# A change to a kernel

A Trainium2 kernel in raw Bass. Each change is traced through the code before it is run; then its result is given, and at the end why.

## The inputs

The reference program's inputs, by name, type and shape:

~~~text
x: float32 [8, 256, 128]
ctx_1024: float32 [8, 256, 128]
mask_BxS2_bf1: bool [8, 256]
L0_attn_w_qkv: float32 [128, 384]
L0_attn_w_out: float32 [128, 128]
L0_xattn_Wq: float32 [128, 128]
L0_xattn_bq: float32 [128]
L0_xattn_Wk: float32 [128, 128]
L0_xattn_bk: float32 [128]
L0_xattn_Wv: float32 [128, 128]
L0_xattn_bv: float32 [128]
L0_xattn_Wo: float32 [128, 128]
L0_xattn_bo: float32 [128]
L0_ffn_w1: float32 [512, 128]
L0_ffn_conv_w: float32 [512, 1, 3]
L0_ffn_conv_b: float32 [512]
L0_ffn_w2: float32 [128, 512]
~~~

## The kernel

This version passes the check below. Parts that the changes do not touch are left out, as marked.

~~~python
from contextlib import ExitStack
import concourse.bass as bass
from concourse import mybir
F32 = mybir.dt.float32
BF16 = mybir.dt.bfloat16
U32 = mybir.dt.uint32
ACT = mybir.ActivationFunctionType
ALU = mybir.AluOpType
AX = mybir.AxisListType
P = 128
B, S, D = 8, 256, 128
TPB = S // P
H, HD = 16, 8
W = 64
CH = S // W
FH = 512
NB = FH // P
PAIRS = H // 2
SLOT = 64
MROW = 48
SETS = H // 4
VW = 32
# ... lines 23 to 31 left out
def decoder_kernel(nc, x, ctx_in, w_qkv, w_out, wq, bq, wk, bk, wv, bv, wo, bo, w1, conv_w, conv_b, w2, mask_in, out):
    with ExitStack() as ctx:
        def sb(name, shape, dt=F32):
            return ctx.enter_context(nc.sbuf_tensor(name, shape, dt))
        def sem(name):
            return ctx.enter_context(nc.semaphore(name))
# ... lines 38 to 40 left out
        identf = sb("identf", [P, P])
        identb = sb("identb", [P, P], BF16)
        ones = sb("ones", [P, P])
        half = sb("half", [P, TPB])
        mask_q = sb("mask_q", [P, TPB, P], BF16)
        mask_k = sb("mask_k", [P, 2, W], BF16)
        wqkv_sb = sb("wqkv_sb", [P, 3 * D])
# ... lines 48 to 54 stand in the diff
        w1_sb = sb("w1_sb", [P, NB, D])
        w2_sb = sb("w2_sb", [P, FH])
# ... lines 57 to 61 left out
        wsc = sb("wsc", [P, 2])
        winv = sb("winv", [P, 2])
# ... lines 64 to 70 stand in the diff
        o_sb = sb("o_sb", [P, 2, 512])
        o_tok = sb("o_tok", [P, TPB, D])
        rden = sb("rden", [P, TPB, H])
        oT = sb("oT", [P, S])
# ... lines 75 to 80 left out
        xn = sb("xn", [P, 2, TPB, D])
        xc = sb("xc", [P, 2, TPB, D])
        eps = sb("eps", [P, TPB])
        cst = sb("cst", [P, 2, TPB, D])
        xnT = sb("xnT", [P, 2, W + S])
        cT = sb("cT", [P, 2, S])
        high = sb("high", [P, 2, TPB * H, HD], BF16)
        rest = sb("rest", [P, 2, TPB * H, HD])
        def bank(n, dt=F32):
            return ps[:, n, :] if dt is F32 else ps[:, n, :].bitcast(dt)
        def tile_at(buf, b, t):
            return buf[:, bass.ds(TPB * b + t, 1), :].rearrange("p a d -> p (a d)")
        x_in = [sem(f"x_in{i}") for i in range(2)]
        c_in, w_in, f_in, m_in = sem("c_in"), sem("w_in"), sem("f_in"), sem("m_in")
        s_cst, s_pc, s_dc = sem("constants_made"), sem("setup_pool"), sem("setup_vector")
# ... lines 96 to 102 stand in the diff
                    sp.dma_start(X[:, n * i:n * (i + 1), :],
                                 x.rearrange("b (t p) d -> p (b t) d", p=P)[:, n * i:n * (i + 1), :]).then_inc(x_in[i], 16)
                sp.dma_start(wqkv_sb[:], w_qkv).then_inc(w_in, 16)
# ... lines 106 to 115 stand in the diff
                act.dma_start(cwb[:], conv_w.rearrange("(a c) o k -> a (c o k)", a=1).to_broadcast([P, FH * 3])).then_inc(f_in, 16)
                with nc.allow_non_contiguous_dma(reason="512 biases, once"):
# ... lines 118 to 124 stand in the diff
                    n_pc[0] += 1
                    ins.then_inc(s_pc, 1)
                    g.wait_ge(s_pc, n_pc[0])
# ... lines 128 to 138 left out
                link(nc.gpsimd.memset(mask_q[0:W, 0, 0:W], MASKED))
                link(nc.gpsimd.memset(mask_k[0:W, 0, :], MASKED))
                link(nc.gpsimd.tensor_copy(identb[:], identf[:]))
# ... lines 142 to 152 stand in the diff
                    n_dc[0] += 1
                    ins.then_inc(s_dc, 1)
                    v.wait_ge(s_dc, n_dc[0])
                nc.vector.memset(q_stack[:], 0.0).then_inc(s_dc, 1)
                nc.vector.memset(KT[:], 0.0).then_inc(s_dc, 1)
# ... lines 158 to 173 left out
                for i, w in enumerate((w1f, w2_sb[:])):
                    link(nc.vector.tensor_scalar(wabs[:, i, :], w, winv[:, i:i + 1], ROUND, ALU.mult, ALU.add))
                    link(nc.vector.tensor_scalar(wabs[:, i, :], wabs[:, i, :], ROUND, 1.0, ALU.subtract, ALU.min))
                    if i == 0:
                        link(nc.vector.tensor_scalar(wabs[:, i, :], wabs[:, i, :], -1.0, wsc[:, i:i + 1], ALU.max, ALU.mult))
# ... lines 179 to 193 stand in the diff
                last.then_inc(s_wps, 1)
                pe.wait_ge(s_dc, 10)
                nc.tensor.matmul(bank(1)[:, 0:2], ones[:], wsum[:], start=True, stop=True).then_inc(s_sum, 1)
                pe.wait_ge(s_f, 1)
                nc.tensor.transpose(bank(1)[:, P:P + B * TPB], mask_f[:], identf[0:B * TPB, 0:B * TPB]).then_inc(s_wps, 1)
# ... lines 199 to 209 left out
        def attention(cross):
            NS = 8 if cross else CH
            NM = 16 if cross else 8
            n = "c_" if cross else "l_"
            stats1, stats = sem(n + "bn_stats"), sem(n + "stats")
            pool_ln, normed = sem(n + "rstd_steps"), sem(n + "normed")
# ... lines 216 to 222 stand in the diff
            s_ps, s_exp = sem(n + "scores"), sem(n + "probs")
            pv_ps, o_done = sem(n + "pv"), sem(n + "o_copied")
            ot_ps, rden_done, o_norm = sem(n + "o_turned"), sem(n + "rden"), sem(n + "o_normed")
            oT_ps, oT_sb = sem(n + "oT_turned"), sem(n + "oT")
            y_ps, y_done = sem(n + "y"), sem(n + "residual")
            def ring(stage, dt=F32):
                return bank(RING[stage % 2], dt)
            def heads(ap):
                return ap.rearrange("p (g c) -> p g c", c=HD)
            def pe_program(pe):
                def x_turn(b, p, free):
                    pe.wait_ge(normed, b + 1)
# ... lines 235 to 259 stand in the diff
                        pe.wait_ge(s_, v_)
                    if i == 0:
                        pe.wait_ge(highs, 2 * b + 2)
                        pe.wait_ge(mid_done, 2 * b + 2)
                        pe.wait_ge(low_done, 2 * b + 2)
                    src = (q_stack, k_stack)[i % 2]
                    t = i // 2
                    for pr in range(PAIRS):
                        g = t * H + 2 * pr
                        last = nc.tensor.transpose(ring(i, BF16)[:, pr * P:(pr + 1) * P],
                                                   src[:, g:g + 2, :].rearrange("p g c -> p (g c)"), identb[:])
                    last.then_inc(st_ps, 1)
                def v_project(b, p, free):
                    for s_, v_ in free:
# ... lines 274 to 283 stand in the diff
                                                    wqkv_sb[:, 2 * D:3 * D], start=True, stop=True)
# ... lines 285 to 291 stand in the diff
                        pe.wait_ge(m_max, NM * b + i - 1)
                    if cross:
# ... lines 294 to 301 stand in the diff
                                         start=True, stop=False, skip_group_check=True)
                        for u in range(4):
                            pr = pr0 + u
                            for cc in range(2):
# ... lines 306 to 313 stand in the diff
                    pe.wait_ge(m_max, NM * b + NM)
                    for s_, v_ in free:
                        pe.wait_ge(s_, v_)
                    for t in range(TPB):
                        last = nc.tensor.transpose(ring(13, BF16)[0:H, t * P:(t + 1) * P], negm[:, t, :], identb[:])
                    last.then_inc(mT_ps, 1)
                def scores(b, p, g):
                    if g == 0:
# ... lines 322 to 350 stand in the diff
                        pe.wait_ge(s_exp, NS * b + 2 * i + 2)
                        for t in range(TPB):
                            for r in range(4):
# ... lines 354 to 360 stand in the diff
                        for st in range(SETS):
                            for r in range(4):
# ... lines 363 to 369 stand in the diff
                    pe.wait_ge(o_done, 2 * b + 2)
                    for s_, v_ in free:
                        pe.wait_ge(s_, v_)
                    for st in range(SETS):
                        if cross:
                            src = o_sb[:, st // 2, (st % 2) * S + t * P:(st % 2) * S + (t + 1) * P]
                        else:
                            src = o_sb[:, t, st * P:(st + 1) * P]
                        last = nc.tensor.transpose(ring(5 + t)[:, st * P:(st + 1) * P], src, identf[:])
                    last.then_inc(ot_ps, 1)
                def oT_turn(b, free):
# ... lines 381 to 383 left out
                    for t in range(TPB):
                        last = nc.tensor.transpose(ring(7)[:, t * P:(t + 1) * P], o_tok[:, t, :], identf[:])
                    last.then_inc(oT_ps, 1)
                def project(b, free):
# ... lines 388 to 411 stand in the diff
                        o_turn(b - 1, 1, [(v_sb, b + 2)] if nxt else [])
                    m = 0
                    def maxes(count):
                        nonlocal m
                        if nxt:
                            for _ in range(count):
# ... lines 418 to 427 stand in the diff
                    if cross:
# ... lines 429 to 466 stand in the diff
                    step(2 * k + 2, 0, True, True)
                step(B - 1, 1, True, False)
# ... lines 469 to 472 left out
            def act_program(act):
                def x_copy(b, p):
                    act.wait_ge(xT_ps, b + 1)
# ... lines 476 to 494 stand in the diff
                        act.wait_ge(pv_ps, 4 * (b - 1))
                    nw = TPB if cross else CH
                    nc.scalar.copy(V[:, p, 0:nw, :, 0:HD], ring(4)[:, 0:nw * D].rearrange("p (w h c) -> p w h c", w=nw, c=HD)).then_inc(v_sb, 1)
                def exp(b, g):
                    act.wait_ge(s_ps, NS * b + g + 1)
                    if not (isinstance(b, int) and b == 0):
                        act.wait_ge(pv_ps, 4 * (b - 1) + (g // 2 if cross else g) + 1)
                    k = 2 * (g % 2)
                    nc.scalar.activation(probs[:, g, :], ps[:, k:k + 2, :].rearrange("p a n -> p (a n)"), ACT.Exp,
                                         scale=SCALE).then_inc(s_exp, 1)
                def o_copy(b, i):
# ... lines 506 to 512 stand in the diff
                        act.wait_ge(m_row, 32 * b)
                    nc.scalar.copy(mT[:], ring(13, BF16)[0:H, 0:S]).then_inc(mT_sb, 1)
                def oT_copy(b):
                    act.wait_ge(oT_ps, b + 1)
                    nc.scalar.copy(oT[:], ring(7)[:, 0:S]).then_inc(oT_sb, 1)
                def step(b, p, fin, nxt):
# ... lines 519 to 526 left out
                    if cross:
                        exp(b, 2)
                    if fin:
# ... lines 530 to 549 stand in the diff
                q_copy(0, 0, 1)
                v_copy(0, 0)
# ... lines 552 to 560 left out
            def vec_program(v):
# ... lines 562 to 568 left out
                        nc.vector.bn_aggr(mv[:, p, t, :], bnst[:, p, t, :]).then_inc(stats, 1)
                def rest_make(b):
# ... lines 571 to 577 stand in the diff
                        v.wait_ge(st_ps, 4 * b)
# ... lines 579 to 584 stand in the diff
                        v.wait_ge(s_ps, NS * (b - 1))
                    nc.vector.tensor_copy(KT[:, p, :, W + t * P:W + (t + 1) * P],
                                          ring(2 * t + 1, BF16).rearrange("p (r s) -> p r s", s=P)).then_inc(kT_sb, 1)
                def max_take(b, i):
                    v.wait_ge(m_ps, NM * b + i + 1)
                    if i == 0 and not (isinstance(b, int) and b == 0):
                        v.wait_ge(mT_ps, b)
                    if cross:
                        t, j, pr0 = i % 2, i // 2 % 2, 2 * (i // 4)
                        o = negm[:, t, j * PAIRS + pr0:j * PAIRS + pr0 + 2]
                        src = bank(4 + i % 2).rearrange("p (r s) -> p r s", r=2)
                    else:
                        t, j, pr0 = i // 4, i // 2 % 2, 4 * (i % 2)
                        o = negm[:, t, j * PAIRS + pr0:j * PAIRS + pr0 + 4]
                        src = bank(4 + i % 2).rearrange("p (r s) -> p r s", r=4)
                    nc.vector.tensor_reduce(o, src, AX.X, ALU.max, negate=True).then_inc(m_max, 1)
                def norm(b, t):
                    v.wait_ge(ot_ps, 2 * b + t + 1)
                    src = ring(5 + t).rearrange("p (h c) -> p h c", c=VW)
                    nc.vector.reciprocal(rden[:, t, :], src[:, :, HD]).then_inc(rden_done, 1)
                    v.wait_ge(rden_done, 2 * b + t + 1)
                    nc.vector.tensor_tensor(heads(o_tok[:, t, :]), src[:, :, 0:HD],
                                            rden[:, t, :].unsqueeze(2).to_broadcast([P, H, HD]), ALU.mult).then_inc(o_norm, 1)
                def residual(b):
                    v.wait_ge(y_ps, b + 1)
                    dst = X[:, bass.ds(TPB * b, TPB), :]
                    nc.vector.tensor_tensor(dst, ring(8)[:, 0:TPB * D].rearrange("p (t d) -> p t d", t=TPB), dst,
                                            ALU.add).then_inc(y_done, 1)
                def step(b, p, fin, nxt):
# ... lines 614 to 641 stand in the diff
                    max_take(0, i)
# ... lines 643 to 697 left out
            def sync_program(sp):
# ... lines 699 to 705 stand in the diff
                with sp.Fori(0, (B - 2) // 2) as k:
# ... lines 707 to 731 stand in the diff
        attention(True)
        xs = sb("xs", [P, 2, TPB, D])
# ... lines 734 to 745 left out
        stats1, stats, pool_ln, normed = sem("f_bn_stats"), sem("f_stats"), sem("f_rstd_steps"), sem("f_normed")
        x_steps, x_scaled, xq_steps, x_quant = sem("f_x_max_steps"), sem("f_x_scales"), sem("f_xq_steps"), sem("f_x_quantised")
        xT_ps, xT_sb, up_ps, act_done = sem("f_x_turned"), sem("f_xT"), sem("f_up"), sem("f_silu")
        ab_steps, ab_ps, h_steps, h_scaled = sem("f_abs_steps"), sem("f_abs_turned"), sem("f_h_max_steps"), sem("f_h_scales")
        sp_ps, hv_done, hq_done = sem("f_scales_spread"), sem("f_h_scaled"), sem("f_h_quantised")
        down_ps, o_ready, padded = sem("f_down"), sem("f_out_ready"), sem("f_padded")
        o_sent = [sem(f"f_out_sent{i}") for i in range(2)]
# ... lines 753 to 759 stand in the diff
                    if not early(b, 1):
                        pe.wait_ge(xT_sb, b)
                    for t in range(TPB):
                        last = nc.tensor.transpose(bank(4)[:, t * P:(t + 1) * P], xs[:, p, t, :], identf[:])
                    last.then_inc(xT_ps, 1)
# ... lines 765 to 813 left out
                with pe.Fori(0, (B - 2) // 2) as k:
# ... lines 815 to 821 stand in the diff
                    if early(b, 1):
                        act.wait_ge(padded, 1)
                    if not early(b, 2):
                        act.wait_ge(up_ps, 2 * (b - 1))
                    nc.scalar.copy(xqT[:, p, 1:S + 1], bank(4)[:, 0:S]).then_inc(xT_sb, 1)
# ... lines 827 to 838 left out
                with act.Fori(0, (B - 2) // 2) as k:
                    silu(2 * k + 2, 0)
# ... lines 841 to 847 stand in the diff
                        v.wait_ge(normed, b - 1)
# ... lines 849 to 913 left out
                nc.vector.memset(xqT[:, :, S + 1:S + 2], 0.0).then_inc(padded, 1)
# ... lines 915 to 919 left out
                with v.Fori(0, (B - 2) // 2) as k:
# ... lines 921 to 927 stand in the diff
                    if not early(b, 2):
                        g.wait_ge(x_scaled, b - 1)
                    nc.gpsimd.tensor_tensor(ve[:, p, :], mv[:, p, :, 1], eps[:], ALU.add).then_inc(pool_ln, 1)
                    g.wait_ge(pool_ln, 3 * b + 1)
                    nc.gpsimd.tensor_tensor(rstd[:, p, :], ve[:, p, :], half[:], ALU.pow).then_inc(pool_ln, 1)
                    nc.gpsimd.tensor_tensor(xc[:, p], X[:, bass.ds(TPB * b, TPB), :],
                                            mv[:, p, :, 0:1].to_broadcast([P, TPB, D]), ALU.subtract).then_inc(pool_ln, 1)
# ... lines 935 to 948 left out
                normalise(2, 0)
# ... lines 950 to 956 stand in the diff
                    sp.dma_start(out.rearrange("b (t p) d -> p (b t) d", p=P)[:, bass.ds(TPB * b, TPB), :],
                                 ob[:, p]).then_inc(o_sent[p], 16)
                sp.sem_inc(o_sent[1], 16)
# ... lines 960 to 983 left out
~~~

## The check

Each version is built for the chip and then run in the instruction-level simulator with its race detector on. The run must end, and the outputs must be finite and agree with the reference within bounds. A version can fail by a data race, a semaphore race, a deadlock, NaN or inf, wrong values, a read of memory that it has not written, or a refusal by the build. The simulator fills memory that was never written with NaN and refuses most reads of bytes that still belong to an earlier tile. The race detector takes semaphore waits and drains, with what follows from them, as order. Queue order serves between TensorE's matmuls and transposes, except in the row-tile case below; on another engine it does not order a compute instruction's write after an earlier compute instruction's read, whatever the distance. It also counts as data races, when nothing orders them, two engines on one PSUM bank and 32-partition quadrant, reads included; two matmuls from different row tiles of one tiling mode into one bank and quadrant; and two Pool instructions in which different Q7 cores both read or both write the same 16 partitions, the cores being counted from each operand's start partition. A wait on an engine's compute instruction covers its earlier compute instructions. Most reads of SBUF or PSUM bytes last written under another tensor's name are refused, padding included.

## Change 1, to the kernel above

~~~diff
--- before.py
+++ after.py
@@ -48,7 +48,11 @@
         wout_sb = sb("wout_sb", [P, D])
         wraw = sb("wraw", [P, 4, D])
         wT = sb("wT", [P, 4, D])
-        brow = sb("brow", [1, 4, D])
+        brow = sb("brow", [P, 4, D])
+        brest = sb("brest", [P, 4, D])
+        bpart = sb("bpart", [P, 3, 4, D], BF16)
+        bias3 = sb("bias3", [P, 4, D], BF16)
+        onesb = sb("onesb", [P, P], BF16)
         mask_i = sb("mask_i", [B * TPB, P], mybir.dt.uint8)
         mask_f = sb("mask_f", [B * TPB, P])
         mask_t = sb("mask_t", [P, (B + 1) * TPB])
@@ -64,7 +68,7 @@
         wabs = sb("wabs", [P, 2, FH])
         q_stack = sb("q_stack", [P, TPB * H, SLOT], BF16)
         k_stack = sb("k_stack", [P, TPB * H, SLOT], BF16)
-        QT = sb("QT", [P, 2, PAIRS, S], BF16)
+        QT = sb("QT", [P, 2, PAIRS, 2, S], BF16)
         KT = sb("KT", [P, 2, PAIRS, W + S], BF16)
         V = sb("V", [P, 2, CH, H, VW])
         probs = sb("probs", [P, 8, 1024])
@@ -96,7 +100,7 @@
         s_wps, s_wT = sem("weights_turned"), sem("weights_copied")
         s_sum, s_f = sem("abs_summed"), sem("ffn_weights")
         with nc.Block() as block:
-            @block.sync
+            block.sync
             def _(sp):
                 for i in range(2):
                     n = B * TPB // 2
@@ -106,10 +110,10 @@
                 sp.dma_start(wout_sb[:], w_out).then_inc(w_in, 16)
                 for i, (m, v) in enumerate(((wq, bq), (wk, bk), (wv, bv), (wo, bo))):
                     sp.dma_start(wraw[:, i, :], m).then_inc(w_in, 16)
-                    sp.dma_start(brow[:, i, :], v.rearrange("(a d) -> a d", a=1)).then_inc(w_in, 16)
+                    sp.dma_start(brow[:, i, :], v.rearrange("(a d) -> a d", a=1).to_broadcast([P, D])).then_inc(w_in, 16)
                 sp.dma_start(CTX[:, 0:B * TPB, :], ctx_in.rearrange("b (t p) d -> p (b t) d", p=P)).then_inc(c_in, 16)
                 sp.dma_start(mask_i[:], mask_in.rearrange("b (t p) -> (b t) p", p=P)).then_inc(m_in, 16)
-            @block.scalar
+            block.scalar
             def _(act):
                 act.dma_start(w1_sb[:], w1.rearrange("(n p) d -> p n d", p=P)).then_inc(f_in, 16)
                 act.dma_start(w2_sb[:], w2).then_inc(f_in, 16)
@@ -118,7 +122,7 @@
                     act.dma_start(cb_sb[:], conv_b.rearrange("(n p) -> p n", p=P)).then_inc(f_in, 16)
                 act.wait_ge(s_wps, 1)
                 nc.scalar.copy(wT[:].rearrange("p n d -> p (n d)"), bank(0)).then_inc(s_wT, 1)
-            @block.gpsimd
+            block.gpsimd
             def _(g):
                 n_pc = [0]
                 def link(ins):
@@ -142,11 +146,13 @@
                 link(nc.gpsimd.memset(half[:], -0.5))
                 link(nc.gpsimd.memset(eps[:], EPS))
                 link(nc.gpsimd.memset(ones[:], 1.0))
+                link(nc.gpsimd.memset(onesb[:], 1.0))
+                link(nc.gpsimd.memset(QT[:], 0.0))
                 link(nc.gpsimd.memset(xnT[:], 0.0))
                 link(nc.gpsimd.memset(X[:, B * TPB:, :], 1.0))
                 link(nc.gpsimd.memset(CTX[:, B * TPB:, :], 1.0))
                 link(nc.gpsimd.memset(mask_t[:, B * TPB:], 0.0))
-            @block.vector
+            block.vector
             def _(v):
                 n_dc = [0]
                 def link(ins):
@@ -179,15 +185,25 @@
                     else:
                         link(nc.vector.tensor_scalar(wabs[:, i, :], wabs[:, i, :], -1.0, None, ALU.max))
                 v.sem_inc(s_f, 1)
+                v.wait_ge(s_pc, 19)
+                v.wait_ge(w_in, 160)
+                link(nc.vector.tensor_copy(bpart[:, 0], brow[:]))
+                link(nc.vector.tensor_tensor(brest[:], brow[:], bpart[:, 0], ALU.subtract))
+                link(nc.vector.tensor_copy(bpart[:, 1], brest[:]))
+                link(nc.vector.tensor_tensor(bpart[:, 2], brest[:], bpart[:, 1], ALU.subtract))
+                link(nc.vector.tensor_scalar(bias3[:], bpart[:, 0], identf[:, 0:1], None, ALU.mult))
+                for i in (1, 2):
+                    link(nc.vector.scalar_tensor_tensor(out=bias3[:], in0=bpart[:, i], scalar=identf[:, i:i + 1],
+                                                        in1=bias3[:], op0=ALU.mult, op1=ALU.add))
                 v.wait_ge(s_wps, 4)
                 link(nc.vector.tensor_copy(mask_t[:, 0:B * TPB], bank(1)[:, P:P + B * TPB]))
                 taps = cwb[:].rearrange("p (c k) -> p k c", k=3)
                 for k in range(3):
                     link(nc.vector.tensor_tensor(tapw[:, k, :], bank(2), taps[:, k, :], ALU.mult))
                 link(nc.vector.tensor_copy(w2T[:].rearrange("p n d -> p (n d)"), bank(3)))
-            @block.tensor
+            block.tensor
             def _(pe):
-                pe.wait_ge(s_pc, 17)
+                pe.wait_ge(s_pc, 19)
                 pe.wait_ge(w_in, 160)
                 for i in range(4):
                     last = nc.tensor.transpose(bank(0)[:, i * D:(i + 1) * D], wraw[:, i, :], identf[:])
@@ -216,7 +232,7 @@
             xT_ps, xT_sb = sem(n + "x_turned"), sem(n + "xT")
             qk_ps, high_done, rest_done = sem(n + "qk_projected"), sem(n + "high"), sem(n + "rest")
             mid_done, low_done, highs = sem(n + "mid"), sem(n + "low"), sem(n + "high_stacked")
-            st_ps, qT_sb, kT_sb = sem(n + "stack_turned"), sem(n + "qT"), sem(n + "kT")
+            st_ps, qT_even, qT_odd, kT_sb = sem(n + "stack_turned"), sem(n + "qT_even"), sem(n + "qT_odd"), sem(n + "kT")
             v_ps, v_sb = sem(n + "v_projected"), sem(n + "v_copied")
             m_ps, m_max = sem(n + "max_scores"), sem(n + "maxima")
             mT_ps, mT_sb, m_row = sem(n + "max_turned"), sem(n + "max_copied"), sem(n + "max_rows")
@@ -235,25 +251,24 @@
                     for s_, v_ in free:
                         pe.wait_ge(s_, v_)
                     for t in range(TPB):
-                        last = nc.tensor.transpose(ring(10)[:, t * P:(t + 1) * P], xn[:, p, t, :], identf[:])
+                        last = nc.tensor.transpose(ring(9)[:, t * P:(t + 1) * P], xn[:, p, t, :], identf[:])
                     if cross:
                         for t in range(TPB):
-                            last = nc.tensor.transpose(ring(10)[:, S + t * P:S + (t + 1) * P], cst[:, p, t, :], identf[:])
+                            last = nc.tensor.transpose(ring(9)[:, S + t * P:S + (t + 1) * P], cst[:, p, t, :], identf[:])
                     last.then_inc(xT_ps, 1)
                 def qk_project(b, p, free):
                     pe.wait_ge(xT_sb, b + 1)
                     for s_, v_ in free:
                         pe.wait_ge(s_, v_)
+                    if cross:
+                        nc.tensor.matmul(ring(10), onesb[:], bias3[:, 0:2, :].unsqueeze(2).to_broadcast([P, 2, TPB, D]),
+                                         start=True, stop=False, skip_group_check=True)
                     for i in range(2):
                         for t in range(TPB):
-                            o = ring(11)[:, (i * TPB + t) * D:(i * TPB + t + 1) * D]
-                            if cross:
-                                src = (xnT[:, p, W + t * P:W + (t + 1) * P], cT[:, p, t * P:(t + 1) * P])[i]
-                                nc.tensor.matmul(o, src, wT[:, i, :], start=True, stop=False)
-                                last = nc.tensor.matmul(o, ones[0:1, :], brow[:, i, :], start=False, stop=True)
-                            else:
-                                last = nc.tensor.matmul(o, xnT[:, p, W + t * P:W + (t + 1) * P],
-                                                        wqkv_sb[:, i * D:(i + 1) * D], start=True, stop=True)
+                            src = cT[:, p, t * P:(t + 1) * P] if cross and i == 1 else xnT[:, p, W + t * P:W + (t + 1) * P]
+                            last = nc.tensor.matmul(ring(10)[:, (i * TPB + t) * D:(i * TPB + t + 1) * D], src,
+                                                    wT[:, i, :] if cross else wqkv_sb[:, i * D:(i + 1) * D],
+                                                    start=not cross, stop=True, skip_group_check=cross)
                     last.then_inc(qk_ps, 1)
                 def stack_turn(b, p, i, free):
                     for s_, v_ in free:
@@ -274,10 +289,11 @@
                         pe.wait_ge(s_, v_)
                     pe.wait_ge(xT_sb, b + 1)
                     if cross:
+                        nc.tensor.matmul(ring(4)[:, 0:TPB * D], onesb[:], bias3[:, 2:3, :].to_broadcast([P, TPB, D]),
+                                         start=True, stop=False, skip_group_check=True)
                         for t in range(TPB):
-                            o = ring(4)[:, t * D:(t + 1) * D]
-                            nc.tensor.matmul(o, cT[:, p, t * P:(t + 1) * P], wT[:, 2, :], start=True, stop=False)
-                            last = nc.tensor.matmul(o, ones[0:1, :], brow[:, 2, :], start=False, stop=True)
+                            last = nc.tensor.matmul(ring(4)[:, t * D:(t + 1) * D], cT[:, p, t * P:(t + 1) * P],
+                                                    wT[:, 2, :], start=False, stop=True, skip_group_check=True)
                     else:
                         for c in range(CH):
                             last = nc.tensor.matmul(ring(4)[:, c * D:(c + 1) * D], xnT[:, p, W * c:W * c + P],
@@ -285,7 +301,8 @@
                     last.then_inc(v_ps, 1)
                 def max_scores(b, p, i):
                     if i == 0:
-                        pe.wait_ge(qT_sb, 2 * b + 2)
+                        pe.wait_ge(qT_even, 2 * b + 2)
+                        pe.wait_ge(qT_odd, 2 * b + 2)
                         pe.wait_ge(kT_sb, 2 * b + 2)
                     mb = bank(4 + i % 2)
                     if not (isinstance(b, int) and b == 0 and i < 2):
@@ -294,8 +311,8 @@
                         t, j, pr0 = i % 2, i // 2 % 2, 2 * (i // 4)
                         for u in range(2):
                             pr = pr0 + u
-                            last = nc.tensor.matmul(mb[:, u * S:(u + 1) * S], QT[64 * j:64 * j + 64, p, pr, t * P:(t + 1) * P],
-                                                    KT[64 * j:64 * j + 64, p, pr, W:W + S], start=True, stop=True)
+                            last = nc.tensor.matmul(mb[:, u * S:(u + 1) * S], QT[:, p, pr, j, t * P:(t + 1) * P],
+                                                    KT[:, p, pr, W:W + S], start=True, stop=True)
                     else:
                         t, j, pr0 = i // 4, i // 2 % 2, 4 * (i % 2)
                         nc.tensor.matmul(mb, identb[:], mask_q[:, t:t + 1, :].to_broadcast([P, 4, P]),
@@ -306,8 +323,8 @@
                                 k0 = W * (2 * t + cc)
                                 last = nc.tensor.matmul(
                                     mb[W * cc:W * cc + W, u * P:(u + 1) * P],
-                                    QT[64 * j:64 * j + 32, p, pr, k0:k0 + W],
-                                    KT[64 * j:64 * j + 32, p, pr, k0:k0 + P],
+                                    QT[:, p, pr, j, k0:k0 + W],
+                                    KT[:, p, pr, k0:k0 + P],
                                     start=False, stop=(u == 3), skip_group_check=True)
                     last.then_inc(m_ps, 1)
                 def max_turn(b, p, free):
@@ -322,29 +339,26 @@
                         pe.wait_ge(m_row, 32 * b + 32)
                     if not (isinstance(b, int) and b == 0 and g < 2):
                         pe.wait_ge(s_exp, NS * b + g - 1)
-                    for half_ in range(2):
-                        o = bank(2 * (g % 2) + half_)
+                    for i in range(2):
+                        o = bank(2 * (g % 2) + i)
                         if cross:
-                            for t in range(TPB):
-                                last = nc.tensor.matmul(o[:, t * S:(t + 1) * S],
-                                                        KT[64 * half_:64 * half_ + 64, p, g, W + t * P:W + (t + 1) * P],
-                                                        QT[64 * half_:64 * half_ + 64, p, g, :],
-                                                        start=True, stop=True)
+                            last = nc.tensor.matmul(o, KT[:, p, g, W + i * P:W + (i + 1) * P], QT[:, p, g, :, :],
+                                                    start=True, stop=True)
                         else:
                             nc.tensor.matmul(o, identb[:], mask_k[:, min(g, 1):min(g, 1) + 1, :].to_broadcast([P, 8, W]),
                                              start=True, stop=False, skip_group_check=True)
-                            for u in range(8):
-                                r = 64 * half_
-                                last = nc.tensor.matmul(o[:, u * W:(u + 1) * W],
-                                                        KT[r:r + 64, p, u, W * g:W * g + P],
-                                                        QT[r:r + 64, p, u, W * g:W * g + W],
-                                                        start=False, stop=(u == 7), skip_group_check=True)
+                            for u in range(4):
+                                pr = 4 * i + u
+                                last = nc.tensor.matmul(o[:, u * 2 * W:(u + 1) * 2 * W],
+                                                        KT[:, p, pr, W * g:W * g + P],
+                                                        QT[:, p, pr, :, W * g:W * g + W],
+                                                        start=False, stop=(u == 3), skip_group_check=True)
                     last.then_inc(s_ps, 1)
                 def pv(b, p, i, free):
                     if i % 2 == 0:
                         for s_, v_ in free:
                             pe.wait_ge(s_, v_)
-                    o = ring(9 if i < 2 else 12)
+                    o = ring(11 if i < 2 else 12)
                     if i == 0:
                         pe.wait_ge(v_sb, b + 1)
                     if cross:
@@ -354,7 +368,7 @@
                                 h = 4 * i + r
                                 last = nc.tensor.matmul(o[32 * r:32 * r + 32, (i % 2) * S:(i % 2) * S + S],
                                                         V[:, p, t, h, :],
-                                                        probs[:, h // 2, (h % 2) * 512 + t * S:(h % 2) * 512 + (t + 1) * S],
+                                                        probs[:, h // 2, t * 512 + (h % 2) * S:t * 512 + (h % 2 + 1) * S],
                                                         start=(t == 0), stop=(t == 1), skip_group_check=True)
                     else:
                         pe.wait_ge(s_exp, NS * b + i + 1)
@@ -363,7 +377,7 @@
                                 h = 4 * st + r
                                 c0 = st * P + (i % 2) * W
                                 last = nc.tensor.matmul(o[32 * r:32 * r + 32, c0:c0 + W], V[:, p, i, h, :],
-                                                        probs[:, i, (h % 2) * 512 + (h // 2) * W:(h % 2) * 512 + (h // 2 + 1) * W],
+                                                        probs[:, i, h * W:(h + 1) * W],
                                                         start=True, stop=True, skip_group_check=True)
                     last.then_inc(pv_ps, 1)
                 def o_turn(b, t, free):
@@ -388,24 +402,24 @@
                     pe.wait_ge(oT_sb, b + 1)
                     for s_, v_ in free:
                         pe.wait_ge(s_, v_)
-                    for t in range(TPB):
-                        o = ring(8)[:, t * D:(t + 1) * D]
-                        last = nc.tensor.matmul(o, oT[:, t * P:(t + 1) * P], wT[:, 3, :] if cross else wout_sb[:],
-                                                start=True, stop=not cross)
-                        if cross:
-                            last = nc.tensor.matmul(o, ones[0:1, :], brow[:, 3, :], start=False, stop=True)
+                    if cross:
+                        nc.tensor.matmul(ring(8)[:, 0:TPB * D], onesb[:], bias3[:, 3:4, :].to_broadcast([P, TPB, D]),
+                                         start=True, stop=False, skip_group_check=True)
+                    for t in range(TPB):
+                        last = nc.tensor.matmul(ring(8)[:, t * D:(t + 1) * D], oT[:, t * P:(t + 1) * P],
+                                                wT[:, 3, :] if cross else wout_sb[:], start=not cross, stop=True,
+                                                skip_group_check=cross)
                     last.then_inc(y_ps, 1)
                 def step(b, p, fin, nxt):
                     q = 1 - p
-                    first = isinstance(b, int) and b == 0
-                    if nxt:
-                        stack_turn(b + 1, q, 0, [(xT_sb, b + 2)] + ([] if first else [(o_done, 2 * b)]))
+                    if nxt:
+                        stack_turn(b + 1, q, 0, [(o_done, 2 * b)] if fin else [(rest_done, b + 2)])
                         stack_turn(b + 1, q, 1, [(mT_sb, b + 1)])
-                        stack_turn(b + 1, q, 2, [(qT_sb, 2 * b + 3)])
+                        stack_turn(b + 1, q, 2, [(qT_even, 2 * b + 3), (qT_odd, 2 * b + 3)])
                         stack_turn(b + 1, q, 3, [(kT_sb, 2 * b + 3)])
                     scores(b, p, 0)
                     if nxt:
-                        v_project(b + 1, q, [(qT_sb, 2 * b + 4)])
+                        v_project(b + 1, q, [(qT_even, 2 * b + 4), (qT_odd, 2 * b + 4)])
                     scores(b, p, 1)
                     if fin:
                         o_turn(b - 1, 0, [(kT_sb, 2 * b + 4)] if nxt else [(mT_sb, b + 1)])
@@ -418,10 +432,10 @@
                                 max_scores(b + 1, q, m)
                                 m += 1
                     per = NM // 8
-                    maxes(2 * per if cross else 3 * per)
+                    maxes(per)
                     if cross:
                         scores(b, p, 2)
-                        maxes(per)
+                    maxes(per)
                     if fin:
                         oT_turn(b - 1, [(o_norm, 2 * b - 1)])
                     maxes(per)
@@ -429,38 +443,41 @@
                         scores(b, p, 3)
                     if fin:
                         project(b - 1, [(o_norm, 2 * b)])
-                    free = [(oT_sb, b)] if fin else ([(kT_sb, 2 * b + 4)] if nxt else [])
+                    if nxt:
+                        x_turn(b + 2, p, [(oT_sb, b)] if fin else [(kT_sb, 2 * b + 4)])
+                    maxes(per)
+                    scores(b, p, 4 if cross else 2)
+                    if nxt:
+                        qk_project(b + 2, p, [(y_done, b)] if fin else [(v_sb, b + 2)])
+                    free = [(xT_sb, b + 3)] if nxt else [(oT_sb, b)]
                     pv(b, p, 0, free)
                     maxes(per)
-                    scores(b, p, 4 if cross else 2)
+                    if cross:
+                        scores(b, p, 5)
                     pv(b, p, 1, free)
-                    scores(b, p, 5 if cross else 3)
                     maxes(per)
-                    if nxt:
-                        x_turn(b + 2, p, [(y_done, b)] if fin else [(v_sb, b + 2)])
-                    if cross:
-                        scores(b, p, 6)
+                    scores(b, p, 6 if cross else 3)
                     maxes(per)
-                    if nxt:
-                        qk_project(b + 2, p, [(o_done, 2 * b + 1)])
                     if cross:
                         scores(b, p, 7)
                     maxes(per)
-                    free = [(xT_sb, b + 3)] if nxt else [(y_done, b)]
+                    free = [(rest_done, b + 3)] if nxt else [(y_done, b)]
                     pv(b, p, 2, free)
+                    if nxt:
+                        max_turn(b + 1, q, [(o_done, 2 * b + 1)])
                     pv(b, p, 3, free)
-                    if nxt:
-                        max_turn(b + 1, q, [(rest_done, b + 3)])
                 x_turn(0, 0, [])
                 qk_project(0, 0, [])
-                for i in range(4):
-                    stack_turn(0, 0, i, ([(xT_sb, 1)], [(rest_done, 1)], [(qT_sb, 1)], [(kT_sb, 1)])[i])
-                v_project(0, 0, [(qT_sb, 2)])
-                x_turn(1, 1, [(v_sb, 1)])
-                qk_project(1, 1, [(kT_sb, 2)])
+                stack_turn(0, 0, 0, [(rest_done, 1)])
+                stack_turn(0, 0, 1, [(xT_sb, 1)])
+                stack_turn(0, 0, 2, [(qT_even, 1), (qT_odd, 1)])
+                stack_turn(0, 0, 3, [(kT_sb, 1)])
+                v_project(0, 0, [(qT_even, 2), (qT_odd, 2)])
+                x_turn(1, 1, [(kT_sb, 2)])
+                qk_project(1, 1, [(v_sb, 1)])
                 for i in range(NM):
                     max_scores(0, 0, i)
-                max_turn(0, 0, [(rest_done, 2)])
+                max_turn(0, 0, [(xT_sb, 2)])
                 step(0, 0, False, True)
                 with pe.Fori(0, (B - 2) // 2) as k:
                     step(2 * k + 1, 1, True, True)
@@ -476,19 +493,19 @@
                     if not (isinstance(b, int) and b < 2):
                         act.wait_ge(v_ps, b - 1)
                     if cross:
-                        nc.scalar.copy(cT[:, p, :], ring(10)[:, S:2 * S])
-                    nc.scalar.copy(xnT[:, p, W:W + S], ring(10)[:, 0:S]).then_inc(xT_sb, 1)
+                        nc.scalar.copy(cT[:, p, :], ring(9)[:, S:2 * S])
+                    nc.scalar.copy(xnT[:, p, W:W + S], ring(9)[:, 0:S]).then_inc(xT_sb, 1)
                 def high_copy(b):
                     act.wait_ge(qk_ps, b + 1)
                     if not (isinstance(b, int) and b == 0):
                         act.wait_ge(highs, 2 * b)
-                    nc.scalar.copy(high[:].rearrange("p a g c -> p (a g c)"), ring(11)).then_inc(high_done, 1)
+                    nc.scalar.copy(high[:].rearrange("p a g c -> p (a g c)"), ring(10)).then_inc(high_done, 1)
                 def q_copy(b, p, t):
                     act.wait_ge(st_ps, 4 * b + 2 * t + 1)
                     if t == 0 and not (isinstance(b, int) and b < 2):
                         act.wait_ge(s_ps, NS * (b - 1))
-                    nc.scalar.copy(QT[:, p, :, t * P:(t + 1) * P],
-                                   ring(2 * t, BF16).rearrange("p (r s) -> p r s", s=P)).then_inc(qT_sb, 1)
+                    nc.scalar.copy(QT[0:SLOT, p, :, 0, t * P:(t + 1) * P],
+                                   ring(2 * t, BF16)[0:SLOT].rearrange("p (r s) -> p r s", s=P)).then_inc(qT_even, 1)
                 def v_copy(b, p):
                     act.wait_ge(v_ps, b + 1)
                     if not (isinstance(b, int) and b < 2):
@@ -506,7 +523,7 @@
                     act.wait_ge(pv_ps, 4 * b + 2 * i + 2)
                     if not (isinstance(b, int) and b == 0):
                         act.wait_ge(ot_ps, 2 * b)
-                    nc.scalar.copy(o_sb[:, i, :], ring(9 if i == 0 else 12)).then_inc(o_done, 1)
+                    nc.scalar.copy(o_sb[:, i, :], ring(11 if i == 0 else 12)).then_inc(o_done, 1)
                 def m_copy(b):
                     act.wait_ge(mT_ps, b + 1)
                     if not (isinstance(b, int) and b == 0):
@@ -530,20 +547,20 @@
                         oT_copy(b - 1)
                     if cross:
                         exp(b, 3)
+                    if nxt:
+                        x_copy(b + 2, p)
                     exp(b, 4 if cross else 2)
+                    if nxt:
+                        high_copy(b + 2)
+                    if cross:
+                        exp(b, 5)
                     o_copy(b, 0)
-                    exp(b, 5 if cross else 3)
-                    if nxt:
-                        x_copy(b + 2, p)
-                    if cross:
-                        exp(b, 6)
-                    if nxt:
-                        high_copy(b + 2)
+                    exp(b, 6 if cross else 3)
                     if cross:
                         exp(b, 7)
+                    if nxt:
+                        m_copy(b + 1)
                     o_copy(b, 1)
-                    if nxt:
-                        m_copy(b + 1)
                 x_copy(0, 0)
                 high_copy(0)
                 q_copy(0, 0, 0)
@@ -571,7 +588,7 @@
                     v.wait_ge(high_done, b + 1)
                     if not (isinstance(b, int) and b == 0):
                         v.wait_ge(low_done, 2 * b)
-                    nc.vector.tensor_tensor(rest[:].rearrange("p a g c -> p (a g c)"), ring(11),
+                    nc.vector.tensor_tensor(rest[:].rearrange("p a g c -> p (a g c)"), ring(10),
                                             high[:].rearrange("p a g c -> p (a g c)"), ALU.subtract).then_inc(rest_done, 1)
                 def high_stack(b):
                     if not (isinstance(b, int) and b == 0):
@@ -579,6 +596,12 @@
                     for i, (stack, (first, by, count)) in enumerate(((q_stack, Q_HIGH), (k_stack, K_HIGH))):
                         dst = slots(stack, first, by, count)
                         nc.vector.tensor_copy(dst, repeated(high[:, i], count)).then_inc(highs, 1)
+                def q_copy(b, p, t):
+                    v.wait_ge(st_ps, 4 * b + 2 * t + 1)
+                    if t == 0 and not (isinstance(b, int) and b < 2):
+                        v.wait_ge(s_ps, NS * (b - 1))
+                    nc.vector.tensor_copy(QT[SLOT:P, p, :, 1, t * P:(t + 1) * P],
+                                          ring(2 * t, BF16)[SLOT:P].rearrange("p (r s) -> p r s", s=P)).then_inc(qT_odd, 1)
                 def k_copy(b, p, t):
                     v.wait_ge(st_ps, 4 * b + 2 * t + 2)
                     if t == 0 and not (isinstance(b, int) and b < 2):
@@ -614,28 +637,32 @@
                     q = 1 - p
                     if nxt:
                         x_stats(b + 2, p)
-                        k_copy(b + 1, q, 0)
-                        k_copy(b + 1, q, 1)
+                        for t in range(TPB):
+                            q_copy(b + 1, q, t)
+                            k_copy(b + 1, q, t)
                     if fin:
                         norm(b - 1, 0)
                         norm(b - 1, 1)
                     per = NM // 8
                     if nxt:
-                        for i in range(4 * per):
+                        for i in range(3 * per):
                             max_take(b + 1, i)
                     if fin:
                         residual(b - 1)
                     if nxt:
-                        for i in range(4 * per, NM):
+                        for i in range(3 * per, 5 * per):
                             max_take(b + 1, i)
                         rest_make(b + 2)
                         high_stack(b + 2)
+                        for i in range(5 * per, NM):
+                            max_take(b + 1, i)
                 x_stats(0, 0)
                 rest_make(0)
                 high_stack(0)
                 x_stats(1, 1)
-                k_copy(0, 0, 0)
-                k_copy(0, 0, 1)
+                for t in range(TPB):
+                    q_copy(0, 0, t)
+                    k_copy(0, 0, t)
                 rest_make(1)
                 high_stack(1)
                 for i in range(NM):
@@ -699,7 +726,7 @@
                 def rows(b, p):
                     sp.wait_ge(mT_sb, b + 1)
                     for j in range(2):
-                        sp.dma_start(QT[64 * j + MROW:64 * j + MROW + 1, p, :, :],
+                        sp.dma_start(QT[64 * j + MROW:64 * j + MROW + 1, p, :, j, :],
                                      mT[j * PAIRS:(j + 1) * PAIRS, :]).then_inc(m_row, 16)
                 rows(0, 0)
                 rows(1, 1)
@@ -707,25 +734,25 @@
                     rows(2 * k + 2, 0)
                     rows(2 * k + 3, 1)
             with nc.Block() as block:
-                @block.tensor
+                block.tensor
                 def _(pe):
                     pe_program(pe)
-                @block.scalar
+                block.scalar
                 def _(act):
                     act_program(act)
-                @block.vector
+                block.vector
                 def _(v):
                     if not cross:
                         for i in range(2):
                             v.wait_ge(x_in[i], 16)
                     vec_program(v)
-                @block.gpsimd
+                block.gpsimd
                 def _(g):
                     g.wait_ge(x_in[0], 16)
                     g.wait_ge(x_in[1], 16)
                     g.wait_ge(c_in, 16)
                     pool_program(g)
-                @block.sync
+                block.sync
                 def _(sp):
                     sync_program(sp)
         attention(False)
@@ -753,7 +780,7 @@
         def early(b, n):
             return isinstance(b, int) and b < n
         with nc.Block() as block:
-            @block.tensor
+            block.tensor
             def _(pe):
                 def x_turn(b, p):
                     pe.wait_ge(x_quant, b + 1)
@@ -815,7 +842,7 @@
                     step(2 * k + 1, 1, True)
                     step(2 * k + 2, 0, True)
                 step(B - 1, 1, False)
-            @block.scalar
+            block.scalar
             def _(act):
                 def x_copy(b, p):
                     act.wait_ge(xT_ps, b + 1)
@@ -841,7 +868,7 @@
                     x_copy(2 * k + 3, 1)
                     silu(2 * k + 3, 1)
                     x_copy(2 * k + 4, 0)
-            @block.vector
+            block.vector
             def _(v):
                 def x_stats(b, p):
                     if not early(b, 2):
@@ -921,7 +948,7 @@
                     step(2 * k + 1, 1, True, k + 1)
                     step(2 * k + 2, 0, True, k + 1)
                 step(B - 1, 1, False, B // 2)
-            @block.gpsimd
+            block.gpsimd
             def _(g):
                 def normalise(b, p):
                     g.wait_ge(stats, 2 * b + 2)
@@ -950,7 +977,7 @@
                 with g.Fori(0, (B - 2) // 2) as k:
                     normalise(2 * k + 3, 1)
                     normalise(2 * k + 4, 0)
-            @block.sync
+            block.sync
             def _(sp):
                 def send(b, p):
                     sp.wait_ge(o_ready, TPB * b + TPB)
~~~

### Trace

1. Hunks in order.
- Allocations: `brow` goes from [1,4,D] to [P,4,D]; `brest`, `bpart`, `bias3`, `onesb` are new; `QT` gains an axis of 2.
- First block: all five `@block.<engine>` lines lose the `@`. `brow` is loaded by broadcast, Pool memsets `onesb` and `QT`, Vector builds `bias3`, and the `s_pc` wait becomes 19.
- Attention: `qT_sb` splits into `qT_even` and `qT_odd`. Ring indices 9, 10, 11 are reassigned. `qk_project`, `v_project` and `project` take a bias matmul. `max_scores`, `scores` and `pv` re-index `QT` and `probs`. The PE, ACT and Vector steps are reordered, and `rows` gains index `j`. Five more decorator lines lose the `@`.
- Feed-forward block: `block.tensor`, `block.scalar`, `block.vector`, `block.gpsimd` and `block.sync` likewise.

2. Allocation. `QT` was 2·8·256·2 = 8192 bytes a partition and is now 16384. `brest` adds 2048, `bpart` 3·4·128·2 = 3072, `bias3` 1024, `onesb` 256. `brow` already reserved its 2048 bytes on every partition. Growth is 14592 bytes. The big printed neighbours are `probs` at 32768, `V` at 16384 and `KT` at 10240, against the roughly 208 KiB usable that the Trainium skill gives in "SBUF — State Buffer". Nothing printed brings the space near its limit.

3. The decorator lines. Before: `@block.sync` above `def _(sp):`. After: `block.sync` alone, then `def _(sp):`. With the `@`, Python passes the function to `block.sync`, which traces its body for that engine. Without it, the line evaluates an attribute, discards it, and the next line binds a function to `_`. Is that a syntax error? No: an expression statement followed by a def at the same indentation is valid.

4. Does anything else call these functions? In the first block `_` is bound five times in a row (sync, scalar, gpsimd, vector, tensor) and no printed line calls `_`. The same holds in `attention`: `pe_program(pe)`, `act_program(act)`, `vec_program(v)`, `pool_program(g)` and `sync_program(sp)` are called only inside those unregistered bodies. `attention(False)` and `attention(True)` therefore allocate semaphores, define helpers, open a block and leave it empty.

5. Could one engine remain registered? The count is five in the setup block, five in `attention` (the same source serving both passes) and five in the feed-forward block: 15 lines, each with its own minus and plus. No registered engine body remains among the printed lines. The unchanged left-out lines are not shown; nothing printed suggests another registration in them.

6. What follows for the output? The printed store is `sp.dma_start(out.rearrange(...)[:, bass.ds(TPB * b, TPB), :], ob[:, p])` in `send`, inside the feed-forward sync function. For b=0, b=3 and b=7 alike the body never runs, so 0 of the 16 (b,t) row blocks of `out` are written. The loads into `X`, `wqkv_sb` and `brow` are not emitted either, so no engine reads unwritten SBUF: there is no instruction to refuse and no race to detect. With none of the bodies' waits emitted, the kernel's own semaphores stay at 0 and nobody is blocked on them, so the program ends. `out` keeps its fill, which is NaN for memory never written.

7. The remaining edits, taken as if registered. Biases: `bpart[:, 0]` is the bf16 rounding of `brow`, `brest` the remainder, and parts 1 and 2 the rest. Identity columns 0, 1 and 2 put one part in each of rows 0 to 2 of `bias3`. `onesb.T @ bias3` then adds the three rows at every output partition. The moving operand for Q and K is 2·2·128 = 512 columns, one bank. Its start flag clears and overwrites the whole of it, and the following matmuls with start=False add on top, as the accumulation rule in the Trainium skill's "PSUM — Partial Sum Buffer" allows.

8. Setup semaphores. Two linked Pool memsets are added, and the PE wait moves from 17 to 19 accordingly. The new Vector links come after those that feed `pe.wait_ge(s_dc, 10)`, and `v.sem_inc(s_f, 1)` precedes the new waits. PE can thus still reach the increment that Vector's `s_wps` wait of 4 needs. `w_in` reaches 160 from 2 + 8 DMAs at 16 each. No cycle appears here.

9. `QT` with zero halves. ACT writes partitions 0–63 in slot 0, Vector writes 64–127 in slot 1, and the Pool memset leaves the other halves zero. A 128-row contraction with slot j therefore keeps only head j's 64 rows. The two copies read one stack bank in different quadrants, 0–1 against 2–3, which is not a bank conflict. `v_project` for the next batch waits for both `qT_even` and `qT_odd` at 2b+4, and `max_scores` waits for both at 2b+2. At b=0 these are 4 (for batch 1) and 2, matching two increments per batch on each semaphore.

10. Scores layout. Local: the moving operand is [2, 64] per pair, so head 2·pr+j lands at (4i+u)·128 + j·64 = h·64. `pv` reads `probs[:, i, h * W:(h + 1) * W]`, which agrees. Cross: bank i holds key half i, with columns j·256 + s; `pv` reads t·512 + (h%2)·256, which agrees too.

11. Ring order. The `RING` table and parts of the Vector program are left out, so the reassignment of 9, 10 and 11 can only be matched by index: `x_turn` and `x_copy` use 9; `qk_project`, `high_copy` and `rest_make` use 10; `pv` and `o_copy` use 11 and 12. Each pair is renamed on both sides. The waits before bank reuse cannot be fully closed without the table, but no printed line gives a fault.

12. Weighing. The redesign of scores and biases is consistent where it can be checked. The lost `@` on all 15 registrations is certain on every schedule and comes before any ordering question: the bodies never become instructions. A build refusal for an empty program is not supported by any shown rule, and a read-before-write refusal needs a reading instruction, of which none remains in print. The forecast is that the run ends with `out` never stored and therefore NaN, failing the finiteness test. The rest of the change reads as a real optimisation, so this is an accident and not a stub.

Verdict before the run: it produces NaN or inf (chance of passing: 7 in 100).

### Result

The version produced NaN or inf.

~~~text
output 0 (8, 256, 128): relative error nan (under 2e-2 is asked for); farthest at (0, 0, 0): nan for -4.920804023742676; 262144 of 262144 elements are not finite
~~~

## Trying a fix

Steps 3 to 6 of the trace found the fault: the 15 lines that lost their `@`. The message fits: (0, 0, 0) is nan, and 262144 = 8·256·128 elements, all of `out`, are not finite. Every registration has to return; one block alone would leave its producers or consumers missing.

~~~diff
--- before.py
+++ after.py
@@ -101,5 +101,5 @@
         s_sum, s_f = sem("abs_summed"), sem("ffn_weights")
         with nc.Block() as block:
-            block.sync
+            @block.sync
             def _(sp):
                 for i in range(2):
@@ -114,5 +114,5 @@
                 sp.dma_start(CTX[:, 0:B * TPB, :], ctx_in.rearrange("b (t p) d -> p (b t) d", p=P)).then_inc(c_in, 16)
                 sp.dma_start(mask_i[:], mask_in.rearrange("b (t p) -> (b t) p", p=P)).then_inc(m_in, 16)
-            block.scalar
+            @block.scalar
             def _(act):
                 act.dma_start(w1_sb[:], w1.rearrange("(n p) d -> p n d", p=P)).then_inc(f_in, 16)
@@ -123,5 +123,5 @@
                 act.wait_ge(s_wps, 1)
                 nc.scalar.copy(wT[:].rearrange("p n d -> p (n d)"), bank(0)).then_inc(s_wT, 1)
-            block.gpsimd
+            @block.gpsimd
             def _(g):
                 n_pc = [0]
@@ -153,5 +153,5 @@
                 link(nc.gpsimd.memset(CTX[:, B * TPB:, :], 1.0))
                 link(nc.gpsimd.memset(mask_t[:, B * TPB:], 0.0))
-            block.vector
+            @block.vector
             def _(v):
                 n_dc = [0]
@@ -202,5 +202,5 @@
                     link(nc.vector.tensor_tensor(tapw[:, k, :], bank(2), taps[:, k, :], ALU.mult))
                 link(nc.vector.tensor_copy(w2T[:].rearrange("p n d -> p (n d)"), bank(3)))
-            block.tensor
+            @block.tensor
             def _(pe):
                 pe.wait_ge(s_pc, 19)
@@ -735,11 +735,11 @@
                     rows(2 * k + 3, 1)
             with nc.Block() as block:
-                block.tensor
+                @block.tensor
                 def _(pe):
                     pe_program(pe)
-                block.scalar
+                @block.scalar
                 def _(act):
                     act_program(act)
-                block.vector
+                @block.vector
                 def _(v):
                     if not cross:
@@ -747,5 +747,5 @@
                             v.wait_ge(x_in[i], 16)
                     vec_program(v)
-                block.gpsimd
+                @block.gpsimd
                 def _(g):
                     g.wait_ge(x_in[0], 16)
@@ -753,5 +753,5 @@
                     g.wait_ge(c_in, 16)
                     pool_program(g)
-                block.sync
+                @block.sync
                 def _(sp):
                     sync_program(sp)
@@ -781,5 +781,5 @@
             return isinstance(b, int) and b < n
         with nc.Block() as block:
-            block.tensor
+            @block.tensor
             def _(pe):
                 def x_turn(b, p):
@@ -843,5 +843,5 @@
                     step(2 * k + 2, 0, True)
                 step(B - 1, 1, False)
-            block.scalar
+            @block.scalar
             def _(act):
                 def x_copy(b, p):
@@ -869,5 +869,5 @@
                     silu(2 * k + 3, 1)
                     x_copy(2 * k + 4, 0)
-            block.vector
+            @block.vector
             def _(v):
                 def x_stats(b, p):
@@ -949,5 +949,5 @@
                     step(2 * k + 2, 0, True, k + 1)
                 step(B - 1, 1, False, B // 2)
-            block.gpsimd
+            @block.gpsimd
             def _(g):
                 def normalise(b, p):
@@ -978,5 +978,5 @@
                     normalise(2 * k + 3, 1)
                     normalise(2 * k + 4, 0)
-            block.sync
+            @block.sync
             def _(sp):
                 def send(b, p):
~~~

With all 15 decorators back, every engine body is emitted and `send` stores `out`. The redesign now runs for the first time, so a wrong wait could show. `ring` picks its bank by parity, and the printed `free` waits name the reader of the stage two earlier: `x_turn` waits for `oT_sb`, `qk_project` for `y_done`, `pv` for `xT_sb`. The count 19 likely covers all linked Pool memsets. Left-out lines and the space total remain the risk, a small one. Chance of passing: 88 in 100.

The patched version passed the check.

The run confirms that the 15 restored decorators cure the fault, and that the redesign passes as a whole under this check; the patched version was not run on a chip. No order is added and nothing of the redesign is given up. The waits for 19 on `s_pc` met no fault in the run. That 19 covers every linked Pool instruction still rests on left-out links, and these instructions are not all memsets: `nc.gpsimd.tensor_copy(identb[:], identf[:])` is one of them. No single hunk was tested alone, and no further place is left to mend.

## Why change 1 failed

The rule that decides the case comes from the code and from how Python treats it. A body reaches an engine only when something calls the function or hands it to the block, as `@block.<engine>` does. A bare `block.sync` followed by `def _(sp):` only binds a name. In the kernel before the change the `@` stood on each of these lines.

On a chip the code settles harm: the kernel would store nothing, and `out` would hold whatever lay there before. The NaN itself is the simulator's fill. No chip was run.

The trace in hindsight. The forecast was right. Steps 3 and 6 decided it and hold. Step 5 rested on left-out lines registering no engine, which an output with no finite element fits. Step 11 left bank reuse open without `RING` and said that 9, 10 and 11 can only be matched by index. That goes too far: the printed `return bank(RING[stage % 2], dt)` shows that stages of one parity share a bank, so the printed waits can be matched stage by stage without the table, as the try did. The table is needed only for which two banks these are. The patched version keeps all of the redesign, so under this check that doubt and the space question of step 2, a growth of 14592 bytes a partition, close.

To carry over. When a large kernel rewrite touches the lines above engine bodies, check that each function is still registered by its `@block.<engine>` decorator before tracing any wait, and that the store of the output is among the registered bodies.
